# A change to a kernel

A Trainium2 kernel in raw Bass. Each change is traced through the code before it is run; then its result is given, and at the end why.

## The inputs

From the reference program:

~~~python
kernel_name = 'mk_metaformer_d2_conv_nchw128_r4_e8d652'
~~~

The reference program's inputs, by name, type and shape:

~~~text
x: float32 [8, 32, 64, 64]
L0_conv_w1_real: float32 [32, 32, 32, 32]
L0_conv_w1_imag: float32 [32, 32, 32, 32]
L0_conv_w2_real: float32 [32, 32, 32, 32]
L0_conv_w2_imag: float32 [32, 32, 32, 32]
L0_ffn_gate_w: float32 [16, 32]
L0_ffn_gate_b: float32 [16]
L0_ffn_weight1: float32 [16, 33, 128]
L0_ffn_weight2: float32 [16, 129, 32]
L1_conv_w_d: float32 [32, 32, 9]
L1_conv_b_d: float32 [32]
L1_conv_w_u: float32 [32, 32, 9]
L1_conv_b_u: float32 [32]
L1_conv_w_r: float32 [32, 32, 9]
L1_conv_b_r: float32 [32]
L1_conv_w_l: float32 [32, 32, 9]
L1_conv_b_l: float32 [32]
L1_ffn_gate_w: float32 [16, 32]
L1_ffn_gate_b: float32 [16]
L1_ffn_weight1: float32 [16, 33, 128]
L1_ffn_weight2: float32 [16, 129, 32]
~~~

## The kernel

This version passes the check below. Parts that the changes do not touch are left out, as marked.

~~~python
from contextlib import ExitStack
import numpy as np
import concourse.bass as bass
from concourse import mybir
B, C, H, W = 8, 32, 64, 64
P = 128
BL, BH = P // C, B * C // P
TOK = H * W
KY = W // 2
NE, NHID = 16, 128
Q = 4
HO = H // Q
TAPS = 9
NT = TOK // P
BANK = 512
NW = 4
WRUN = W // NW
MO = P // 2
CHAINS = ((0, 4), (4, 8))
OC = P // 2
SEEDS = ((0, 1), (1, 2))
KYC = 4
NCH = KY // KYC
X8 = H // 2 // Q
WCOLS = 2 * X8 * KYC * 2 * C
NF = BH * TOK
LN_C_EPS, LN_T_EPS = (1e-6, 1e-6), 1e-5
MASKED = -3.0e38
F32 = mybir.dt.float32
BF16 = mybir.dt.bfloat16
ALU = mybir.AluOpType
ACT = mybir.ActivationFunctionType
AX_X = mybir.AxisListType.X
def build_kernel(nc, x_in, dft, wspec, conv_w, conv_b, gate_w, gate_b, w1, w2, b2, own, out):
    with ExitStack() as ctx:
        def sb(name, shape, dt=F32):
            return ctx.enter_context(nc.sbuf_tensor(name, shape, dt))
        def sem(name):
            return ctx.enter_context(nc.semaphore(name))
        RA, RB, RCD = sb("RA", [P, NF]), sb("RB", [P, NF]), sb("RCD", [P, 2 * NF])
        RC, RD = RCD[:, 0:NF], RCD[:, NF:2 * NF]
        RE = sb("RE", [P, 3 * WCOLS])
        PS = ctx.enter_context(nc.psum_tensor("PS", [P, 8, BANK], F32))
# ... lines 44 to 80 left out
        s_df, s_dr = sem("dft_h_full"), sem("dft_h_drained")
        s_if1, s_res = sem("image_full"), sem("residual_added")
        s_pr, s_lg, s_lgd = sem("projected"), sem("logits_scaled_pool"), sem("logits_scaled_dve")
        s_ld, s_pm = sem("logits_drained"), sem("top8_of_quarter")
        s_mx, s_nm, s_rep = sem("top8_found"), sem("negmax_ready"), sem("top8_replaced")
        s_exp, s_rs, s_msk = sem("exps_ready"), sem("rsum_ready"), sem("weights_masked")
        s_ord = sem("weights_ordered")
        s_wt, s_wtd = sem("weights_turned"), sem("weights_scaled")
        s_rt, s_rr = sem("rsum_turned"), sem("rsum_row_copied")
        s_rb, s_rp = sem("rsum_spread"), sem("rsum_rep_copied")
        s_pl, s_pc = sem("pooled_full"), sem("pooled_copied")
        s_h, s_g = sem("hidden_full"), sem("gelu_done")
        s_o, s_ob = sem("experts_full"), sem("experts_biased")
        s_ot, s_os = sem("experts_turned"), sem("experts_spread")
        s_sc, s_ad = sem("scatter_full"), sem("scatter_added")
        s_ff, s_fd = sem("follower_full"), sem("follower_drained")
        s_st, s_cv = sem("state_ready"), sem("conv_ready")
        s_seed, s_arc, s_pad = sem("bias_in_bank"), sem("row_archived"), sem("state_zeroed")
        s_bits, s_arl = sem("banks_written"), sem("last_rows_archived")
        s_ph = [sem(f"columns_in{j}") for j in range(Q)]
        s_php = [sem(f"columns_in_pool{j}") for j in range(Q)]
        s_co = [sem(f"conv_out{i}") for i in range(NW)]
        s_cop = sem("conv_out_pool")
        s_x3, s_x3d, s_out = sem("conv_added_pool"), sem("conv_added_dve"), sem("stored")
        N_SET, N_PAR = 5, 7
        def blk(region, n):
            return region[:, n * P:(n + 1) * P]
        def banks(b0, nb):
            return PS[:, b0:b0 + nb, :].rearrange("p k c -> p (k c)")
        XB = RB[:, :].rearrange("p (s x z r q b) -> p s x z r q b", s=2, x=X8, z=2 * KYC, r=2, q=Q)
        Z = RCD[:, :].rearrange("p (c x w n) -> p c x w n", c=NCH, x=X8, w=2)
        V = RA[:, :].rearrange("p (c x a r n) -> p c x a r n", c=NCH, x=X8, a=2, r=2)
        V_of_b = RA[:, :].rearrange("p (c m b) -> p c m b", c=NCH, b=B)
        WR = RE[:, :].rearrange("p (s a x y n) -> p s a x y n", s=3, a=2, x=X8, y=KYC)
        imtmp = RE[:, 0:2 * 1024].rearrange("p (s n) -> p s n", s=2)
        square = RE[:, 2 * WCOLS:3 * WCOLS].rearrange("p (s n) -> p s n", s=2)
        LT = RD[:, 0:TOK].rearrange("p (t h n) -> p t h n", h=BH, t=NT)
        L = (RB[:, 0:TOK], RC[:, 0:TOK])
        L2, E = RD[:, 0:TOK], RD[:, TOK:2 * TOK]
        WTOK = RE[:, 0:WCOLS].rearrange("p (t n) -> p t n", t=NT)
        XW = RD.rearrange("p (i b o v) -> p i b o v", i=Q, b=B, o=HO)
        XV = RE[:, 0:NF].rearrange("p (j b o v) -> p j b o v", j=Q, b=B, o=HO)
        XF = RB[:, :].rearrange("p (v j b o) -> p (v j) b o", v=HO, j=Q, b=B)
        CO = RD.rearrange("p (k i w t o) -> p k i w t o", k=NW, i=Q, w=WRUN, t=BH)
        X3 = RA[:, :].rearrange("p (k t i w o) -> p k t i w o", k=NW, t=BH, i=Q, w=WRUN)
        state = RE[:, 2 * WCOLS + 3072:2 * WCOLS + 3072 + 4 * B * (HO + 2)].rearrange(
            "p (s b v) -> p s b v", s=4, b=B)
        def by_run(ap, k):
            return ap.rearrange("p (o i w) -> p i w o", o=HO, i=Q)[:, :, W - WRUN * (k + 1):W - WRUN * k, :]
        G_T1 = 0
        G_LT = (8, 12)
        LN0, EX0 = (0, 16), (8, 24)
        POOL_GROUPS = (1, 3, 5)
        LNS, EXS = (0, 13), (8, 21)
        def slot(j):
            return banks(2 * (j % 4), 2)
        def wait_drained(eng, j):
            eng.wait_ge(s_da, j // 2 + 1)
            if j >= 1:
                eng.wait_ge(s_dd, (j + 1) // 2)
        def wait_one_drained(eng, j):
            eng.wait_ge(s_dd if j % 2 else s_da, j // 2 + 1)
        def turn_slot(g):
            return banks(2 * (g % 2), 2)
        def dft_slot(g):
            return banks(4 + 2 * (g % 2), 2)
        def f1_pairs(g, i):
            o = RC.rearrange("p (t k r h) -> p t h r k", t=BH, k=KY, r=2)[:, g // 4, 16 * (g % 4):16 * (g % 4) + 16]
            return [(o, i.rearrange("p (h r k) -> p h r k", r=2, k=KY))]
        def t1_pairs(j):
            g = j - G_T1
            return [(RA[:, 1024 * g:1024 * g + 1024], slot(j))]
        def xb_pairs(c, first):
            pairs = []
            for bl in (first, first + 1):
                for q in range(Q):
                    i = PS[C * bl:C * bl + C, 2 * (c % 2):2 * (c % 2) + 2, :].rearrange(
                        "p h (z q r x) -> p q h z r x", q=Q, r=2, x=X8)
                    o = XB[C * q:C * q + C, c % 2, :, :, :, q].rearrange("p x z r (h b) -> p b h z r x", h=BH)
                    pairs.append((o[:, bl], i[:, q]))
            return pairs
        def z_bank(c, k):
            return RCD[:, 2048 * c + BANK * k:2048 * c + BANK * (k + 1)]
        def t2_pairs(c):
            pairs = []
            for bh in range(BH):
                o = RB[:, :].rearrange("p (t k b o) -> p t b k o", t=BH, k=KY, b=BL)[:, bh, :, KYC * c:KYC * c + KYC]
                i = turn_slot(c)[:, BANK * bh:BANK * (bh + 1)].rearrange("p (b y o) -> p b y o", b=BL, y=KYC)
                pairs.append((o, i))
            return pairs
        def if2_pairs(g):
            o = RD.rearrange("p (t h r k) -> p t k r h", t=BH, h=H, r=2)[:, g % 2, 8 * (g // 2):8 * (g // 2) + 8]
            return [(o, dft_slot(g).rearrange("p (k r h) -> p k r h", k=8, r=2))]
        def t3_pairs(g):
            return [(RB[:, 1024 * g:1024 * g + 1024], turn_slot(g))]
        def xw_pairs(g, i):
            i = i.rearrange("p (b o i v) -> p i b o v", b=BL, o=4, i=Q)
            return [(XW[:, k, :, 4 * (g % 4):4 * (g % 4) + 4, :].rearrange("p (b t) o v -> p t b o v", t=BH)[:, g // 4],
                     i[:, k]) for k in range(Q)]
        FED = (5, 9)
        def ln_slot(g):
            return banks(2 * (g % 4), 2)
        def lt_pair(l, j):
            g = j - G_LT[l]
            if l == 0:
                return L[0][:, 1024 * g:1024 * g + 1024], slot(j)
            return by_run(L[1], g), slot(j).rearrange("p (i w o) -> p i w o", i=Q, w=WRUN)
        def part(x, l, g):
            if l == 0:
                return x[:, 1024 * g:1024 * g + 1024]
            return x.rearrange("p (h w) -> p h w", w=W)[:, :, W - WRUN * (g + 1):W - WRUN * g]
        CW = (E, RC[:, TOK:2 * TOK])
        def logits(g):
            return LT[:, 8 * (g // 2):8 * (g // 2) + 8, g % 2, :].rearrange("p t (b e) -> p t b e", e=NE)
        def rstd_of(g):
            return rstd[:, :].rearrange("p (t h b) -> p h t b", h=BH, b=BL)[:, g % 2, 8 * (g // 2):8 * (g // 2) + 8, :]
        def centred(l, g):
            return RB[:, 1024 * (7 - g):1024 * (8 - g)] if l else RA[:, 1024 * g:1024 * g + 1024]
        def row_count(s, t):
            return 127 * (s // 2) + 63 * (s % 2) + t + 1
        def state_count(s, t, c):
            return len(CHAINS) * (row_count(s, t) - 1) + c + 1
        def seed_of(c):
            return next(i for i, (c0, c1) in enumerate(SEEDS) if c0 <= c < c1)
        def state_slot(s, u):
            return (u + 3 * (s % 2)) % 4
        def conv_bank(s, u, c):
            b0, b1 = CHAINS[c]
            c0, c1 = SEEDS[seed_of(c)]
            bank = 2 * c0 + (s + u + 1) % 2 * (c1 - c0) + c - c0
            return PS[:, bank, 0:(b1 - b0) * HO].rearrange("p (b v) -> p b v", v=HO)
        def archive_row(eng, s, q, u):
            eng.wait_ge(s_st, state_count(s, Q * q + u, len(CHAINS) - 1))
            return row_at(DST[s], s, q, u), state[:, state_slot(s, u), :, 1:1 + HO]
        def row_at(image, s, q, u):
            if s % 2:
                q, u = HO - 1 - q, Q - 1 - u
            if image is XF:
                return XF[:, Q * q + u]
            if image is XW:
                return XW[:, u, :, q, :]
            return XV[:, u, :, :, q]
        SRC, DST = (XW, XW, XV, XF), (XW, XW, XF, XF)
        MOVED = (5, 5, 4, 2)
        def on_pool(n, m):
            return m == 3 or (m == 2 and n % 2 == 0)
        def wait_columns(eng, j):
            share = sum(on_pool(j, i) for i in range(Q))
            eng.wait_ge(s_ph[j], 16 * (Q * len(MOVED) - share))
            eng.wait_ge(s_php[j], 16 * share)
        def move_rows(eng, n, mine, sems):
            o1 = HO - sum(MOVED[:n])
            o0 = o1 - MOVED[n]
            eng.wait_ge(s_arc, 63 + 63 - Q * o0)
            for j in range(Q):
                for i in range(Q):
                    if mine(j, i):
                        eng.dma_start(XV[C * i:C * i + C, j, :, o0:o1, :],
                                      XW[C * j:C * j + C, i, :, o0:o1, :]).then_inc(sems[j], 16)
        def move_columns(eng, v0, v1, mine, done):
            k = NW - 1 - v0 // (HO // NW)
            w0 = Q * v0 % WRUN
            eng.wait_ge(s_arl, 63 - Q * v0)
            for i in range(Q):
                for bl in range(BL):
                    if mine(i, bl):
                        eng.dma_start(CO[C * bl:C * bl + C, k, i, w0:w0 + Q * (v1 - v0)],
                                      XF[C * i:C * i + C, Q * v0:Q * v1, BH * bl:BH * bl + BH, :]
                                      ).then_inc(done, 16)
        def add_conv(eng, k, bh, done):
            eng.tensor_tensor(X3[:, k, bh], CO[:, k, :, :, bh], by_run(RC[:, TOK * bh:TOK * (bh + 1)], k),
                              ALU.add).then_inc(done, 1)
        block = ctx.enter_context(nc.Block())
        @block.sync
        def _(sp):
            for g in range(8):
                sp.dma_start(RA[:, 1024 * g:1024 * g + 1024], x_in[:, 1024 * g:1024 * g + 1024]).then_inc(s_x[g], 16)
            for c in range(2):
                sp.dma_start(RE[:, WCOLS * c:WCOLS * (c + 1)], wspec[c]).then_inc(s_wc[c], 16)
            for o, i in ((conv_sb, conv_w), (convb_sb, conv_b), (gate_sb, gate_w), (gateb_sb, gate_b),
                         (w2_sb, w2), (b2_sb, b2), (own_sb, own)):
                sp.dma_start(o[:], i).then_inc(s_par, 16)
            sp.dma_start(w1_sb[:], w1[0]).then_inc(s_w1[0], 16)
            for c in range(2, NCH):
                if c == 2:
                    sp.wait_ge(s_sum, 8)
                else:
                    sp.wait_ge(s_mix, 4 * (c - 2))
                sp.dma_start(RE[:, WCOLS * (c % 3):WCOLS * (c % 3 + 1)], wspec[c]).then_inc(s_wc[c % 3], 16)
            sp.wait_ge(s_t0, NCH)
            sp.wait_ge(s_t1, NCH)
            sp.dma_start(RC, x_in).then_inc(s_xr, 16)
            sp.wait_ge(s_h, 1)
            sp.dma_start(w1_sb[:], w1[1]).then_inc(s_w1[1], 16)
            for n in range(len(MOVED)):
                move_rows(sp, n, lambda j, i: n < len(MOVED) - 1 or not on_pool(j, i), s_ph)
            for k in range(3):
                move_columns(sp, 12 - 4 * k, 16 - 4 * k, lambda i, bl: True, s_co[k])
            move_columns(sp, 0, 4, lambda i, bl: not on_pool(i, bl), s_co[3])
            for i in range(2 * NW):
                halves = out.rearrange("p (k t a n) -> p k a t n", k=NW, t=BH, a=2)
                done = RA[:, :].rearrange("p (k t a n) -> p k a t n", k=NW, t=BH, a=2)
                sp.wait_ge(s_ad, 16 + 2 * (i + 1))
                sp.dma_start(halves[:, i // 2, i % 2], done[:, i // 2, i % 2]).then_inc(s_out, 16)
            sp.wait_ge(s_out, 16 * 2 * NW)
        @block.gpsimd
        def _(pool):
            pool.memset(RB[:, :], 0.0).then_inc(s_zero, 1)
            def gate_groups(l):
                for g in range(7):
                    if g in POOL_GROUPS:
                        pool.wait_ge(s_xc, 8 * l + g + 1)
                        pool.wait_ge(s_sum, EX0[l] + g - 1)
                        xc = centred(l, g)
                        pool.tensor_tensor(square[:, 1, 0:1024], xc, xc, ALU.mult).then_inc(s_sqp, 1)
                    if g >= 1:
                        pool.wait_ge(s_rec, EX0[l] + g)
                        pool.tensor_tensor(logits(g - 1), logits(g - 1),
                                           rstd_of(g - 1).unsqueeze(3).to_broadcast([P, 8, BL, NE]),
                                           ALU.mult).then_inc(s_lg, 1)
            gate_groups(0)
            pool.memset(state, 0.0).then_inc(s_pad, 1)
            def archive(s, q, u):
                o, i = archive_row(pool, s, q, u)
                pool.tensor_copy(o, i).then_inc(s_arc, 1)
            for s in range(3):
                if s == 2:
                    move_rows(pool, len(MOVED) - 1, on_pool, s_php)
                    wait_columns(pool, 0)
                    pool.tensor_copy(XF[:, 0], XV[:, 0, :, :, 0])
                for r in range(1, H):
                    archive(s, r // Q, r % Q)
            for k in range(NW - 2):
                pool.wait_ge(s_co[k], 16 * Q * BL)
                for bh in range(BH):
                    add_conv(pool, k, bh, s_x3)
            move_columns(pool, 0, 4, on_pool, s_cop)
            gate_groups(1)
        @block.tensor
        def _(pe):
            def group(j, ins, rhs):
                for n, lhs in enumerate(ins):
                    if rhs is None:
                        m = pe.transpose(blk(slot(j), n), lhs, ident)
                    else:
                        m = pe.matmul(blk(slot(j), n), lhs, rhs, start=True, stop=True)
                m.then_inc(s_full, 1)
            def centre_group(ln, g):
                if ln == 0:
                    pe.wait_ge(s_x[g], 16)
                else:
                    pe.wait_ge(s_ad, 2 * g + 2 if g < 2 else 16)
                if g >= 4:
                    pe.wait_ge(s_fd, 8 * ln + g - 3)
                for n in range(8):
                    if ln == 0:
                        src = blk(RA, 8 * g + n)
                    else:
                        first = 1024 * g + BANK * (n // Q)
                        src = RC[:, first + n % Q:first + BANK:Q]
                    m = pe.matmul(blk(ln_slot(g), n), src, centre, start=True, stop=True)
                m.then_inc(s_cen, 1)
            def norm_tokens(ln, follow):
                def follower(g):
                    pe.wait_ge(s_nrm, 8 * ln + g + 1)
                    follow(g).then_inc(s_ff, 1)
                if ln == 1:
                    follower(0)
                for g in range(2 * ln, 4):
                    centre_group(ln, g)
                for g in range(ln, 8):
                    follower(g)
                    if 1 <= g < 5:
                        centre_group(ln, g + 3)
            def keep_warm(bank, n):
                for _ in range(n):
                    pe.matmul(PS[:, bank, 0:P], warm[:, :], warm[:, :], start=True, stop=True)
            pe.wait_ge(s_set, N_SET)
            keep_warm(7, 42)
            pe.wait_ge(s_dft, 16)
            def dft_w(g):
                for n in range(8):
                    m = pe.matmul(blk(ln_slot(g), n), blk(RD, 8 * g + n), fwd_w, start=True, stop=True)
                return m
            norm_tokens(0, dft_w)
            pe.wait_ge(s_fd, 8)
            pe.wait_ge(s_par, 16 * N_PAR)
            for l in range(2):
                m = pe.matmul(PS[:, 6 + l, 0:BL * NE], centre, gate_sb[:, l, :], start=True, stop=True)
            m.then_inc(s_gp, 1)
            for g in range(8):
                if g == 3:
                    pe.wait_ge(s_gpc, 1)
                if g >= 4:
                    wait_one_drained(pe, G_T1 + g - 4)
                group(G_T1 + g, [blk(RC, 8 * g + n) for n in range(8)], None)
            def spectrum(c):
                if c == 0:
                    wait_one_drained(pe, G_T1 + 4)
                    keep_warm(0, 20)
                    wait_drained(pe, G_T1 + 7)
                if c >= 2:
                    pe.wait_ge(s_xbd, c - 1)
                    pe.wait_ge(s_xba, c - 1)
                for bh in range(BH):
                    for y in range(KYC):
                        m = pe.matmul(blk(PS[:, 2 * (c % 2) + bh, :], y), blk(RA, bh * KY + c * KYC + y), fwd_h,
                                      start=True, stop=True)
                m.then_inc(s_f2, 1)
            def mix(c):
# ... lines 391 to 393 left out
                for k in range(4):
                    if c >= 1:
                        pe.wait_ge(s_md if k < 2 else s_ma, 2 * (c - 1) + k % 2 + 1)
                    for n in range(8):
                        x, y = divmod(8 * k + n, KYC)
# ... lines 399 to 411 left out
            for c in range(NCH):
                if c == 0:
                    pe.wait_ge(s_xbd, NCH)
                    pe.wait_ge(s_xba, NCH)
                pe.wait_ge(s_md, 2 * NCH if c else 2)
                pe.wait_ge(s_ma, 2 * NCH if c else 2)
                for w, full, read in ((1, s_t1, s_tmp), (0, s_t0, s_comb)):
                    if c >= 2:
# ... lines 420 to 424 left out
            def turn(g, ins):
                for n, lhs in enumerate(ins):
                    m = pe.transpose(blk(turn_slot(g), n), lhs, ident)
                m.then_inc(s_tf, 1)
            def turn_spectrum(c):
                pe.wait_ge(s_comb, max(c + 1, NCH - 1))
                if c >= 2:
                    pe.wait_ge(s_td, c - 1)
                turn(c, [V_of_b[:, c, :, b] for b in range(B)])
            def dft_h(g):
                pe.wait_ge(s_td, 2 * (g // 2) + 2)
                if g >= 2:
                    pe.wait_ge(s_dr, g - 1)
                for n in range(8):
                    m = pe.matmul(blk(dft_slot(g), n), blk(RB, KY * (g % 2) + 8 * (g // 2) + n), inv_h,
                                  start=True, stop=True)
                m.then_inc(s_df, 1)
# ... lines 442 to 450 left out
            def turn_image(g):
                if g == 0:
                    pe.wait_ge(s_dr, 7)
                if g == 4:
                    pe.wait_ge(s_dr, 8)
                pe.wait_ge(s_td, 8 + max(g - 1, 0))
                turn(g, [blk(RD, 8 * g + n) for n in range(8)])
            def dft_w_back(g):
                pe.wait_ge(s_td, 8 + g + 1)
                if g < 2:
                    pe.wait_ge(s_dr, 7 + g)
                else:
                    pe.wait_ge(s_res, g - 1)
                for n in range(8):
                    m = pe.matmul(blk(dft_slot(g), n), blk(RB, 8 * g + n), inv_w, start=True, stop=True)
                m.then_inc(s_if1, 1)
# ... lines 467 to 472 left out
            def experts(l):
# ... lines 474 to 478 left out
                if l == 1:
                    pe.wait_ge(s_st, state_count(3, H - 1, len(CHAINS) - 1))
                for g in range(8):
                    if l == 1:
                        if g < 4:
                            pe.wait_ge(s_x3, 2 * (g // 2) + 2)
                        else:
                            pe.wait_ge(s_x3d, g - 3)
                    if g >= 2:
                        pe.wait_ge(s_xc, 8 * l + g - 1)
                    for n in range(8):
                        t, bh = 8 * (g // 2) + n, g % 2
                        src = blk(RC, bh * NT + t) if l == 0 else blk(RA, 8 * g + n)
                        m = pe.matmul(PS[:, 4 * (g % 2) + n // 2, 192 * (n % 2):192 * (n % 2) + 192], src,
                                      proj[:, l, :], start=True, stop=True)
                    m.then_inc(s_pr, 1)
                for g in range(4):
                    if g < 3:
                        pe.wait_ge(s_lg, 6 * l + 2 * g + 2)
                    else:
                        pe.wait_ge(s_lgd, 2 * l + 2)
                    if g % 2 == 0:
# ... lines 501 to 506 left out
                def pool_tokens(g):
                    pe.wait_ge(s_wtd, 4 * l + g + 1)
                    for t in range(8 * g, 8 * g + 8):
                        for bh in range(BH):
                            xc = blk(centred(l, 2 * (t // 8) + bh), t % 8)
                            for a in range(2):
                                own_rows = slice(MO * a, MO * (a + 1))
                                own_cols = slice(MO * bh + 2 * NE * a, MO * bh + 2 * NE * (a + 1))
                                m = pe.matmul(PS[own_rows, 4 + bh, own_cols], xc[:, own_rows], WTOK[:, t, own_cols],
                                              start=(t == 0), stop=(t == NT - 1))
                    return m
                for g in range(4):
                    pe.wait_ge(s_ord if l else s_msk, g + 1)
                    if g >= 2:
                        pe.wait_ge(s_wtd, 4 * l + g - 1)
                    for n in range(8):
                        m = pe.transpose(blk(banks(2 * (g % 2), 2), n), blk(CW[l], 8 * g + n), ident)
                    m.then_inc(s_wt, 1)
                    if g < 2:
                        keep_warm(7, 14)
                    if g == 1 + 2 * l:
                        pe.wait_ge(s_rr, l + 1)
                        pe.matmul(PS[0:C, 7, 0:P], ones[:, :], rs_row[:, :], start=True, stop=True).then_inc(s_rb, 1)
                    if g >= 1:
                        pool_tokens(g - 1)
                pool_tokens(3).then_inc(s_pl, 1)
                keep_warm(3, 16)
                pe.wait_ge(s_pc, l + 1)
                pe.wait_ge(s_w1[l], 16)
                for e in range(NE):
                    for a in range(2):
                        units = slice(MO * a, MO * (a + 1))
                        m = pe.matmul(PS[units, 6, B * e:B * e + B], w1_sb[:, e, units], pooled[:, :, e],
                                      start=True, stop=True)
# ... lines 541 to 552 left out
                for k in range(16):
                    if k >= 4:
                        pe.wait_ge(s_ad, 16 * l + k - 3)
                    if l == 0:
                        bh, ch = divmod(k, 8)
                    else:
                        ch, bh = divmod(k, 2)
                    rhs = CW[l][:, ch * BANK:(ch + 1) * BANK]
                    pe.matmul(PS[:, 4 + k % 4, :], espread[:, BL * bh:BL * bh + BL, :].rearrange("p b o -> p (b o)"), rhs,
                              start=True, stop=True).then_inc(s_sc, 1)
                    if l == 0 and k in FED:
                        centre_group(1, FED.index(k))
            experts(0)
            def turn_rows(g):
                for n in range(8):
                    bl, hb = divmod(n, 2)
                    m = pe.transpose(blk(ln_slot(g), n), blk(RA, 8 * g + BL * hb + bl), ident)
                return m
            norm_tokens(1, turn_rows)
            pe.wait_ge(s_fd, 16)
            pe.wait_ge(s_pad, 1)
            for bank in range(2 * len(CHAINS)):
                m = pe.matmul(PS[:, bank, 0:P], warm[:, :], warm[:, :], start=True, stop=True)
            m.then_inc(s_bits, 1)
            for s in range(4):
                def step(q, u):
                    for c, (b0, b1) in enumerate(CHAINS):
                        pe.wait_ge(s_st, state_count(s, Q * q + u - 1, c))
                        if c == SEEDS[seed_of(c)][0]:
                            pe.wait_ge(s_seed, len(SEEDS) * (63 * s + Q * q + u - 1) + seed_of(c) + 1)
                        for d in range(3):
                            prev = state[:, state_slot(s, u - 1), b0:b1, d:d + HO]
                            for o in range(0, P, OC):
                                m = pe.matmul(conv_bank(s, u, c)[o:o + OC], conv_sb[:, s, d, o:o + OC], prev,
                                              start=False, stop=(d == 2), skip_group_check=True)
                        m.then_inc(s_cv, 1)
                for r in range(1, H):
                    step(r // Q, r % Q)
            experts(1)
        @block.scalar
        def _(act):
            act.dma_start(dft_sb[:], dft).then_inc(s_dft, 16)
            def root(n, first, width, eps):
                act.wait_ge(s_sum, n + 1)
                act.activation(std[:, first:first + width], sums[:, first:first + width], ACT.Sqrt, bias=eps,
                               scale=1.0 / C).then_inc(s_std, 1)
            def norm_tokens(ln, pairs):
                def drain_follower(g):
                    act.wait_ge(s_ff, 8 * ln + g + 1)
                    for o, i in pairs(g, ln_slot(g)):
                        m = act.copy(o, i)
                    m.then_inc(s_fd, 1)
                for g in range(8):
                    if g == 4 - 2 * ln:
                        drain_follower(0)
                    if g >= 4:
                        drain_follower(g - 3)
                    act.wait_ge(s_cen, 8 * ln + g + 1)
                    if LN0[ln] + g >= 2:
                        act.wait_ge(s_sum, LN0[ln] + g - 1)
                    act.activation(square[:, g % 2, 0:1024], ln_slot(g), ACT.Square).then_inc(s_sq, 1)
                    if ln == 1 and g < 2:
                        root(LN0[1] + g, 32 * g, 32, eps_sb[:, 0:1])
                    elif g >= 1 + 2 * ln:
                        root(LN0[ln] + g - 1, 32 * (g - 1), 32, eps_sb[:, 0:1])
                root(LN0[ln] + 7, 224, 32, eps_sb[:, 0:1])
                for g in range(5, 8):
                    drain_follower(g)
            def drain(j, pairs):
                act.wait_ge(s_full, j + 1)
                for o, i in pairs(j):
                    m = act.copy(o, i)
                m.then_inc(s_da, 1)
            act.wait_ge(s_set, N_SET)
            norm_tokens(0, f1_pairs)
            for j in range(G_T1, G_T1 + 8, 2):
                drain(j, t1_pairs)
            def spread(c):
                act.wait_ge(s_f2, c + 1)
                if c == 0:
                    act.wait_ge(s_zero, 1)
                if c >= 2:
                    act.wait_ge(s_mix, 4 * (c - 1))
                for o, i in xb_pairs(c, 2):
                    m = act.copy(o, i)
                m.then_inc(s_xba, 1)
# ... lines 639 to 645 left out
            for c in range(NCH):
# ... lines 647 to 649 left out
                act.copy(imtmp[:, c % 2, :], banks(4 * (c % 2) + 2, 2)).then_inc(s_tmp, 1)
            for first, pairs in ((0, t2_pairs), (8, t3_pairs)):
                for g in range(8):
                    act.wait_ge(s_tf, first + g + 1)
                    for o, i in pairs(g):
                        m = act.copy(o, i)
                    m.then_inc(s_td, 1)
            def experts(l):
                for g in range(8):
                    act.wait_ge(s_pr, 8 * l + g + 1)
                    xc = PS[:, 4 * (g % 2):4 * (g % 2) + 4, 0:384].rearrange("p k (j n) -> p k j n", j=2)[:, :, :, 0:P]
                    t0, bh = 8 * (g // 2), g % 2
                    raw = PS[:, 4 * (g % 2):4 * (g % 2) + 4, 0:384].rearrange("p k (j n) -> p k j n", j=2)[:, :, :, P:]
                    act.copy(LT[:, t0:t0 + 8, bh, :].rearrange("p (k j) n -> p k j n", j=2), raw)
                    if g not in POOL_GROUPS:
                        act.wait_ge(s_sum, EX0[l] + g - 1)
                        act.activation(square[:, g % 2, 0:1024].rearrange("p (k j n) -> p k j n", k=4, j=2), xc,
                                       ACT.Square).then_inc(s_sq, 1)
                    act.copy(centred(l, g).rearrange("p (k j n) -> p k j n", k=4, j=2), xc).then_inc(s_xc, 1)
                    if g >= 1:
                        root(EX0[l] + g - 1, 32 * (g - 1), 32, eps_sb[:, 1:2])
                root(EX0[l] + 7, 224, 32, eps_sb[:, 1:2])
                for j in range(G_LT[l], G_LT[l] + 4):
                    act.wait_ge(s_full, j + 1)
                    o, i = lt_pair(l, j)
                    act.activation(o, i, ACT.Identity, bias=gateb_sb[:, l:l + 1]).then_inc(s_ld, 1)
                act.wait_ge(s_nm, l + 1)
                act.activation(E, L[l], ACT.Exp, bias=negmax[:, :], accum_out=expsum[:, :]).then_inc(s_exp, 1)
                if l == 1:
                    for k in range(NW):
                        act.wait_ge(s_msk, 4 + k + 1)
                        act.copy(CW[1][:, 1024 * k:1024 * k + 1024].rearrange("p (i w o) -> p i w o", i=Q, w=WRUN),
                                 by_run(E, k)).then_inc(s_ord, 1)
                        if k == 0:
                            act.wait_ge(s_rt, l + 1)
                            act.copy(rs_row[:, :], PS[0:1, 6, 0:P]).then_inc(s_rr, 1)
                else:
                    act.wait_ge(s_rt, l + 1)
                    act.copy(rs_row[:, :], PS[0:1, 6, 0:P]).then_inc(s_rr, 1)
                act.wait_ge(s_rb, l + 1)
                act.copy(rs_rep[:, :], PS[0:C, 7, 0:P]).then_inc(s_rp, 1)
                act.wait_ge(s_h, l + 1)
                act.activation(hid[:, :, :].rearrange("p e b -> p (e b)"), PS[:, 6, 0:P], ACT.Gelu).then_inc(s_g, 1)
            act.wait_ge(s_par, 16 * N_PAR)
            experts(0)
            norm_tokens(1, xw_pairs)
            def seed(s, u, i):
                c0, c1 = SEEDS[i]
                n = (CHAINS[c0][1] - CHAINS[c0][0]) * HO
                first = 2 * c0 + (s + u + 1) % 2 * (c1 - c0)
                banks_of = PS[:, first:first + c1 - c0, 0:n]
                act.copy(banks_of, convb_sb[:, s:s + 1].unsqueeze(2).to_broadcast([P, c1 - c0, n])).then_inc(s_seed, 1)
            act.wait_ge(s_bits, 1)
            for u in (1, 2):
                for i in range(len(SEEDS)):
                    seed(0, u, i)
            for s in range(4):
                def step(q, u, after):
                    if after < 4:
                        for i, (c0, c1) in enumerate(SEEDS):
                            act.wait_ge(s_st, state_count(s, Q * q + u, c1 - 1))
                            seed(after, u if after == s else u - 1, i)
                    if s == 3:
                        o, i = archive_row(act, s, q, u)
                        act.copy(o, i).then_inc(s_arl, 1)
                for r in range(1, H):
                    step(r // Q, r % Q, s if r < H - 2 else s + 1)
            experts(1)
        @block.vector
        def _(dve):
            dve.memset(eps_sb[:, 0:1], LN_C_EPS[0]).then_inc(s_set, 1)
            dve.memset(eps_sb[:, 1:2], LN_T_EPS).then_inc(s_set, 1)
            dve.memset(ones[:, :], 1.0).then_inc(s_set, 1)
            dve.memset(pooled[C:C + 1, :, :], 1.0).then_inc(s_set, 1)
            dve.memset(warm[:, :], 0.0).then_inc(s_set, 1)
            def norm_tokens(ln):
                def total(g):
                    dve.wait_ge(s_sq, LNS[ln] + g + 1)
                    dve.tensor_reduce(sums[:, 32 * g:32 * g + 32],
                                      square[:, g % 2, 0:1024].rearrange("p (a c) -> p a c", c=C), AX_X,
                                      ALU.add).then_inc(s_sum, 1)
                def norm(g):
                    r = rstd[:, 32 * g:32 * g + 32]
                    dve.wait_ge(s_std, LN0[ln] + g + 1)
                    dve.reciprocal(r, std[:, 32 * g:32 * g + 32]).then_inc(s_rec, 1)
                    dve.wait_ge(s_rec, LN0[ln] + g + 1)
                    if ln == 0:
                        m = dve.tensor_tensor(RD[:, 1024 * g:1024 * g + 1024].rearrange("p (a c) -> p a c", c=C),
                                              ln_slot(g).rearrange("p (a c) -> p a c", c=C),
                                              r.unsqueeze(2).to_broadcast([P, 32, C]), ALU.mult)
                    else:
                        for hb in range(2):
                            k = slice(BANK * hb, BANK * (hb + 1))
                            m = dve.tensor_tensor(
                                RA[:, 1024 * g:1024 * g + 1024][:, k].rearrange("p (b j c) -> p j b c", b=BL, j=Q),
                                ln_slot(g)[:, k].rearrange("p (j b c) -> p j b c", b=BL, j=Q),
                                r[:, 16 * hb:16 * hb + 16].rearrange("p (j b) -> p j b", b=BL).unsqueeze(3)
                                .to_broadcast([P, Q, BL, C]), ALU.mult)
                    m.then_inc(s_nrm, 1)
                def add_experts(first, last):
                    for k in range(first, last):
                        x2 = RC[:, BANK * k:BANK * (k + 1)]
                        dve.wait_ge(s_sc, k + 1)
                        dve.tensor_tensor(x2, PS[:, 4 + k % 4, :], x2, ALU.add).then_inc(s_ad, 1)
                if ln == 0:
                    total(0)
                    total(1)
                    norm(0)
                    total(2)
                    norm(1)
                    total(3)
                    norm(2)
                else:
                    add_experts(0, FED[0] + 1)
                    total(0)
                    add_experts(FED[0] + 1, FED[1] + 1)
                    norm(0)
                    total(1)
                    add_experts(FED[1] + 1, 16)
                    norm(1)
                    total(2)
                    total(3)
                    norm(2)
                for g in range(3, 8):
                    if g < 7:
                        total(g + 1)
                    norm(g)
            def drain(j, pairs):
                dve.wait_ge(s_full, j + 1)
                for o, i in pairs(j):
                    m = dve.tensor_copy(o, i)
                m.then_inc(s_dd, 1)
            norm_tokens(0)
            dve.wait_ge(s_gp, 1)
            dve.tensor_copy(proj[:, :, P:], PS[:, 6:8, 0:BL * NE]).then_inc(s_gpc, 1)
            for j in range(G_T1 + 1, G_T1 + 8, 2):
                drain(j, t1_pairs)
            def spread(c):
                dve.wait_ge(s_f2, c + 1)
                if c == 0:
                    dve.wait_ge(s_zero, 1)
                if c >= 2:
                    dve.wait_ge(s_mix, 4 * (c - 1))
                for o, i in xb_pairs(c, 0):
                    m = dve.tensor_copy(o, i)
                m.then_inc(s_xbd, 1)
            spread(0)
            for c in range(NCH):
# ... lines 798 to 821 left out
            def experts(l):
                def total(g):
                    if g in POOL_GROUPS:
                        dve.wait_ge(s_sqp, 3 * l + g // 2 + 1)
                    else:
                        dve.wait_ge(s_sq, EXS[l] + (g + 1) // 2 + 1)
                    dve.tensor_reduce(sums[:, 32 * g:32 * g + 32],
                                      square[:, g % 2, 0:1024].rearrange("p (a c) -> p a c", c=C), AX_X,
                                      ALU.add).then_inc(s_sum, 1)
                def scale(g):
                    dve.wait_ge(s_std, EX0[l] + g + 1)
                    dve.reciprocal(rstd_of(g), std[:, 32 * g:32 * g + 32].rearrange("p (t b) -> p t b", b=BL)
                                   ).then_inc(s_rec, 1)
                    if g >= 6:
                        dve.wait_ge(s_rec, EX0[l] + g + 1)
                        dve.tensor_tensor(logits(g), logits(g), rstd_of(g).unsqueeze(3).to_broadcast([P, 8, BL, NE]),
                                          ALU.mult).then_inc(s_lgd, 1)
                if l == 1:
                    dve.wait_ge(s_co[NW - 2], 16 * Q * BL)
                    add_conv(dve, NW - 2, 0, s_x3d)
                    add_conv(dve, NW - 2, 1, s_x3d)
                total(0)
                for g in range(8):
# ... lines 845 to 847 left out
                    if l == 1 and g == 2:
                        share = sum(on_pool(i, bl) for i in range(Q) for bl in range(BL))
                        dve.wait_ge(s_cop, 16 * share)
                        dve.wait_ge(s_co[NW - 1], 16 * (Q * BL - share))
                        add_conv(dve, NW - 1, 0, s_x3d)
                        add_conv(dve, NW - 1, 1, s_x3d)
# ... lines 854 to 864 left out
                def mask(g):
                    left, chosen = (part(x, l, g) for x in (L2, E))
                    dve.scalar_tensor_tensor(out=chosen, in0=left, scalar=MASKED / 2, in1=chosen,
                                             op0=ALU.is_le, op1=ALU.mult).then_inc(s_msk, 1)
                def weigh(g):
                    dve.wait_ge(s_wt, 4 * l + g + 1)
                    dve.tensor_tensor(WTOK[:, 8 * g:8 * g + 8, :].rearrange("p t (b e) -> p (t b) e", e=NE),
                                      banks(2 * (g % 2), 2).rearrange("p (a e) -> p a e", e=NE),
                                      rstd[:, 64 * g:64 * g + 64].unsqueeze(2).to_broadcast([P, 64, NE]),
                                      ALU.mult).then_inc(s_wtd, 1)
# ... lines 875 to 895 left out
                dve.tensor_tensor(eout[:, :, :].rearrange("p b e -> p e b"),
                                  PS[0:C, 7, 0:P].rearrange("p (e b) -> p e b", b=B),
                                  b2_sb[:, l, :].unsqueeze(2).to_broadcast([C, NE, B]), ALU.add).then_inc(s_ob, 1)
                dve.wait_ge(s_ot, l + 1)
                dve.scalar_tensor_tensor(out=espread[:, :, :],
                                         in0=PS[:, 4, 0:C].unsqueeze(1).to_broadcast([P, B, C]),
                                         scalar=rsum[:, :], in1=own_sb[:, :].unsqueeze(2).to_broadcast([P, B, C]),
                                         op0=ALU.mult, op1=ALU.mult).then_inc(s_os, 1)
                if l == 1:
                    for k in range(16):
                        dve.wait_ge(s_sc, 16 + k + 1)
                        run, half, bh = k // 4, k // 2 % 2, k % 2
                        x4 = RA[:, 2048 * run + 1024 * bh + BANK * half:2048 * run + 1024 * bh + BANK * (half + 1)]
                        dve.tensor_tensor(x4, PS[:, 4 + k % 4, :], x4, ALU.add).then_inc(s_ad, 1)
            experts(0)
            norm_tokens(1)
            for s in range(4):
                if s % 2 == 0:
                    if s == 0:
                        dve.wait_ge(s_pad, 1)
                        dve.wait_ge(s_fd, 16)
                    else:
                        wait_columns(dve, 0)
                    for b0, b1 in CHAINS:
                        dve.tensor_copy(state[:, 0, b0:b1, 1:1 + HO], row_at(SRC[s], s, 0, 0)[:, b0:b1, :]).then_inc(s_st, 1)
                else:
                    dve.wait_ge(s_arc, 63 * (s - 1) + 62)
                def step(q, u):
                    for c, (b0, b1) in enumerate(CHAINS):
                        r = Q * q + u
                        dve.wait_ge(s_cv, len(CHAINS) * (63 * s + r - 1) + c + 1)
                        if c == 0 and s == 3 and r > Q:
                            dve.wait_ge(s_arl, r - Q)
                        elif c == 0 and 63 * s + r > Q:
                            dve.wait_ge(s_arc, 63 * s + r - Q)
                        dve.scalar_tensor_tensor(out=state[:, state_slot(s, u), b0:b1, 1:1 + HO], in0=conv_bank(s, u, c),
                                                 scalar=0.0, in1=row_at(SRC[s], s, q, u)[:, b0:b1, :],
                                                 op0=ALU.max, op1=ALU.add).then_inc(s_st, 1)
# ... lines 934 to 938 left out
def dft_tables():
    f = np.float64
    centre = np.eye(P, dtype=f) - np.kron(np.eye(BL), np.full((C, C), 1.0 / C))
    w, ky = np.arange(W), np.arange(KY)
    a = 2 * np.pi * np.outer(w, ky) / W
    fwd_w = np.kron(np.eye(2), np.concatenate([np.cos(a), -np.sin(a)], 1) / W)
# ... lines 945 to 957 left out
def banded(w):
    m = np.zeros((Q, C, 3, Q, C), w.dtype)
    for d in range(3):
        for i in range(Q):
            for j in range(Q):
                k = Q * (d - 1) + i - j + TAPS // 2
                if 0 <= k < TAPS:
                    m[i, :, d, j, :] = w[:, :, k].T
    return m.reshape(P, 3, P)
def kernel(**inputs):
    import concourse.bacc as bacc
    from concourse.bass_utils import run_bass_kernel_spmd
    a = {k: np.asarray(v) for k, v in inputs.items()}
    x = a["x"].reshape(BH, BL, C, TOK).transpose(1, 2, 0, 3).reshape(P, NF)
    ws = np.stack([np.stack([a[f"L0_conv_w{n}_{p}"] for p in ("real", "imag")]) for n in (1, 2)])
    ws = ws.reshape(2, 2, C, C, Q, X8, NCH, KYC).transpose(6, 4, 2, 0, 5, 7, 1, 3).reshape(NCH, P, WCOLS)
    conv_w = np.stack([banded(a[f"L1_conv_w_{s}"]) for s in "durl"], 1)
    conv_b = np.stack([np.tile(a[f"L1_conv_b_{s}"], Q) for s in "durl"], 1)
# ... lines 976 to 979 left out
    gate_b = np.stack([np.tile(a[f"L{l}_ffn_gate_b"], B) for l in range(2)], 1)
# ... lines 981 to 988 left out
    args = [nc.dram_tensor(k, v.shape, F32, kind="ExternalInput").ap() for k, v in arrays.items()]
    args.append(nc.dram_tensor("out", (P, NF), F32, kind="ExternalOutput").ap())
# ... lines 991 to 996 left out
~~~

## The check

Each version is built for the chip and then run in the instruction-level simulator with its race detector on. The run must end, and the outputs must be finite and agree with the reference within bounds. A version can fail by a data race, a semaphore race, a deadlock, NaN or inf, wrong values, a read of memory that it has not written, or a refusal by the build. The simulator fills memory that was never written with NaN and refuses most reads of bytes that still belong to an earlier tile. The race detector takes semaphore waits and drains, with what follows from them, as order. Queue order serves between TensorE's matmuls and transposes, except in the row-tile case below; on another engine it does not order a compute instruction's write after an earlier compute instruction's read, whatever the distance. It also counts as data races, when nothing orders them, two engines on one PSUM bank and 32-partition quadrant, reads included; two matmuls from different row tiles of one tiling mode into one bank and quadrant; and two Pool instructions in which different Q7 cores both read or both write the same 16 partitions, the cores being counted from each operand's start partition. A wait on an engine's compute instruction covers its earlier compute instructions. Most reads of SBUF or PSUM bytes last written under another tensor's name are refused, padding included.

## Change 1, to the kernel above

~~~diff
--- before.py
+++ after.py
@@ -93,7 +93,7 @@
         s_o, s_ob = sem("experts_full"), sem("experts_biased")
         s_ot, s_os = sem("experts_turned"), sem("experts_spread")
         s_sc, s_ad = sem("scatter_full"), sem("scatter_added")
-        s_ff, s_fd = sem("follower_full"), sem("follower_drained")
+        s_ff, s_fd, s_fdd = sem("follower_full"), sem("follower_drained"), sem("last_half_drained_dve")
         s_st, s_cv = sem("state_ready"), sem("conv_ready")
         s_seed, s_arc, s_pad = sem("bias_in_bank"), sem("row_archived"), sem("state_zeroed")
         s_bits, s_arl = sem("banks_written"), sem("last_rows_archived")
@@ -146,7 +146,8 @@
             return banks(4 + 2 * (g % 2), 2)
         def f1_pairs(g, i):
             o = RC.rearrange("p (t k r h) -> p t h r k", t=BH, k=KY, r=2)[:, g // 4, 16 * (g % 4):16 * (g % 4) + 16]
-            return [(o, i.rearrange("p (h r k) -> p h r k", r=2, k=KY))]
+            i = i.rearrange("p (h r k) -> p h r k", r=2, k=KY)
+            return [(o[:, h:h + 8], i[:, h:h + 8]) for h in (0, 8)] if g == 7 else [(o, i)]
         def t1_pairs(j):
             g = j - G_T1
             return [(RA[:, 1024 * g:1024 * g + 1024], slot(j))]
@@ -277,12 +278,15 @@
             for k in range(3):
                 move_columns(sp, 12 - 4 * k, 16 - 4 * k, lambda i, bl: True, s_co[k])
             move_columns(sp, 0, 4, lambda i, bl: not on_pool(i, bl), s_co[3])
-            for i in range(2 * NW):
-                halves = out.rearrange("p (k t a n) -> p k a t n", k=NW, t=BH, a=2)
-                done = RA[:, :].rearrange("p (k t a n) -> p k a t n", k=NW, t=BH, a=2)
+            halves = out.rearrange("p (k t a n) -> p k a t n", k=NW, t=BH, a=2)
+            done = RA[:, :].rearrange("p (k t a n) -> p k a t n", k=NW, t=BH, a=2)
+            for i in range(2 * NW - 1):
                 sp.wait_ge(s_ad, 16 + 2 * (i + 1))
                 sp.dma_start(halves[:, i // 2, i % 2], done[:, i // 2, i % 2]).then_inc(s_out, 16)
-            sp.wait_ge(s_out, 16 * 2 * NW)
+            for t in range(BH):
+                sp.wait_ge(s_ad, 16 + 4 * NW - 1 + t)
+                sp.dma_start(halves[:, NW - 1, 1, t], done[:, NW - 1, 1, t]).then_inc(s_out, 16)
+            sp.wait_ge(s_out, 16 * (2 * NW + 1))
         @block.gpsimd
         def _(pool):
             pool.memset(RB[:, :], 0.0).then_inc(s_zero, 1)
@@ -364,6 +368,7 @@
                 return m
             norm_tokens(0, dft_w)
             pe.wait_ge(s_fd, 8)
+            pe.wait_ge(s_fdd, 1)
             pe.wait_ge(s_par, 16 * N_PAR)
             for l in range(2):
                 m = pe.matmul(PS[:, 6 + l, 0:BL * NE], centre, gate_sb[:, l, :], start=True, stop=True)
@@ -522,7 +527,7 @@
                     for n in range(8):
                         m = pe.transpose(blk(banks(2 * (g % 2), 2), n), blk(CW[l], 8 * g + n), ident)
                     m.then_inc(s_wt, 1)
-                    if g < 2:
+                    if g < 2 - l:
                         keep_warm(7, 14)
                     if g == 1 + 2 * l:
                         pe.wait_ge(s_rr, l + 1)
@@ -570,6 +575,7 @@
                 return m
             norm_tokens(1, turn_rows)
             pe.wait_ge(s_fd, 16)
+            pe.wait_ge(s_fdd, 2)
             pe.wait_ge(s_pad, 1)
             for bank in range(2 * len(CHAINS)):
                 m = pe.matmul(PS[:, bank, 0:P], warm[:, :], warm[:, :], start=True, stop=True)
@@ -599,7 +605,8 @@
             def norm_tokens(ln, pairs):
                 def drain_follower(g):
                     act.wait_ge(s_ff, 8 * ln + g + 1)
-                    for o, i in pairs(g, ln_slot(g)):
+                    moves = pairs(g, ln_slot(g))
+                    for o, i in moves[:len(moves) // 2] if g == 7 else moves:
                         m = act.copy(o, i)
                     m.then_inc(s_fd, 1)
                 for g in range(8):
@@ -722,7 +729,7 @@
             dve.memset(ones[:, :], 1.0).then_inc(s_set, 1)
             dve.memset(pooled[C:C + 1, :, :], 1.0).then_inc(s_set, 1)
             dve.memset(warm[:, :], 0.0).then_inc(s_set, 1)
-            def norm_tokens(ln):
+            def norm_tokens(ln, pairs):
                 def total(g):
                     dve.wait_ge(s_sq, LNS[ln] + g + 1)
                     dve.tensor_reduce(sums[:, 32 * g:32 * g + 32],
@@ -774,12 +781,17 @@
                     if g < 7:
                         total(g + 1)
                     norm(g)
+                dve.wait_ge(s_ff, 8 * ln + 8)
+                moves = pairs(7, ln_slot(7))
+                for o, i in moves[len(moves) // 2:]:
+                    m = dve.tensor_copy(o, i)
+                m.then_inc(s_fdd, 1)
             def drain(j, pairs):
                 dve.wait_ge(s_full, j + 1)
                 for o, i in pairs(j):
                     m = dve.tensor_copy(o, i)
                 m.then_inc(s_dd, 1)
-            norm_tokens(0)
+            norm_tokens(0, f1_pairs)
             dve.wait_ge(s_gp, 1)
             dve.tensor_copy(proj[:, :, P:], PS[:, 6:8, 0:BL * NE]).then_inc(s_gpc, 1)
             for j in range(G_T1 + 1, G_T1 + 8, 2):
@@ -908,12 +920,13 @@
                         x4 = RA[:, 2048 * run + 1024 * bh + BANK * half:2048 * run + 1024 * bh + BANK * (half + 1)]
                         dve.tensor_tensor(x4, PS[:, 4 + k % 4, :], x4, ALU.add).then_inc(s_ad, 1)
             experts(0)
-            norm_tokens(1)
+            norm_tokens(1, xw_pairs)
             for s in range(4):
                 if s % 2 == 0:
                     if s == 0:
                         dve.wait_ge(s_pad, 1)
                         dve.wait_ge(s_fd, 16)
+                        dve.wait_ge(s_fdd, 2)
                     else:
                         wait_columns(dve, 0)
                     for b0, b1 in CHAINS:
~~~

### Trace

1. Hunks in order.
- New semaphore `s_fdd`.
- `f1_pairs` returns two pairs at g = 7, rows h 0..7 and 8..15; source is `ln_slot(7)`, destination RC.
- The stores become seven halves plus two quarters, on `s_ad` and `s_out`.
- PE waits `s_fdd` at 1 before the gate matmuls into banks 6 and 7.
- `keep_warm(7, 14)` runs for `g < 2 - l`.
- PE waits `s_fdd` at 2 before the bank-writing matmuls ahead of the convolution.
- ACT's `drain_follower(7)` copies only the first half of the pairs.
- DVE's `norm_tokens` gets `pairs` and ends by copying the second half, incrementing `s_fdd`; both calls pass the function.
- DVE waits `s_fdd` at 2 before the first state copy.

2. `f1_pairs` at g = 7. `i` is 1024 columns viewed as (h r k) with r = 2 and k = 32, so one h is 64 columns and h = 16 in total. `i[:, 0:8]` is columns 0..511 and `i[:, 8:16]` is columns 512..1023. `ln_slot(7)` is `banks(2 * (7 % 4), 2)`, banks 6 and 7, so the halves are bank 6 and bank 7 exactly. `o` is indexed down to p, h, r, k with 16 rows, and `o[:, h:h + 8]` matches in shape. The two destinations are disjoint h positions of RC.

3. The layer 0 use. `moves` has length 2. ACT copies `moves[:1]`, bank 6, and increments `s_fd` to 8. DVE waits `s_ff` at 8 and copies `moves[1:]`, bank 7. Do the two engines meet in one bank? They use different banks, so concurrent reads are legal. Does DVE wait for something it must itself supply? The PE's `follower(7)` waits `s_nrm` at 8, and `norm(7)` has already been issued on DVE before the new wait. No cycle arises.

4. Overwrite of bank 7 and reads of RC after layer 0. The gate matmuls write banks 6 and 7 after `pe.wait_ge(s_fd, 8)` and `pe.wait_ge(s_fdd, 1)`. The transposes of `blk(RC, 8 * g + n)` come later on the same queue, behind both waits. Both the bank and the RC reads are covered.

5. The stores. For i = 0..6 the waits are 18, 20, ..., 30. The last two wait for 16 + 16 - 1 + t, which is 31 and 32. On DVE, k = 14 gives run 3, half 1, bh 0 and brings `s_ad` to 31; k = 15 gives bh 1 and brings it to 32. The view `(k t a n)` puts `done[:, 3, 1, 0]` at 6144 + 512 and `done[:, 3, 1, 1]` at 6144 + 1024 + 512, the same offsets as `x4`. The DMAs number 7 + 2 = 9, and the final wait is 16 * 9 = 144. Only the full total is waited on. This hunk closes.

6. `keep_warm`. At l = 0, g 0 and 1 keep it; at l = 1 only g = 0 does. The matmuls write zeros into bank 7 with `start=True`, carry no increment and are named by no wait. The later `rs_row` matmul into bank 7 has `start=True` itself. Its removal at l = 1, g = 1 affects nothing that is read.

7. The layer 1 use. Does `xw_pairs(7, ...)` also divide by bank? Its line is `i = i.rearrange("p (b o i v) -> p i b o v", b=BL, o=4, i=Q)`. With b = 4, o = 4, i = 4 the remaining v is 16. Strides in columns are b 256, o 64, i 16, v 1. The returned list has one pair per k in `range(Q)`, with source `i[:, k]`.

8. Columns of each pair: k = 0 reads 0..15, 64..79, ..., with b = 2 and 3 starting at columns 512 and 768. Its last run is 960..975. k = 3 reads 48..63, 112..127, ..., up to 1008..1023. Each k therefore reads from bank 6 (b = 0, 1) and from bank 7 (b = 2, 3). The list has four entries: ACT takes k = 0, 1, and DVE takes k = 2, 3. Both engines read both banks on all 128 partitions, so all four quadrants are shared. The elements are disjoint, but the bank and quadrant are the same.

9. Is there an order between them? ACT: `act.wait_ge(s_ff, 8 * ln + g + 1)`, that is 16, then two copies, then `s_fd` to 16. DVE: `dve.wait_ge(s_ff, 8 * ln + 8)`, also 16, then two `tensor_copy`, then `s_fdd` to 2. The DVE wait on `s_fd` at 16 stands after `norm_tokens(1, xw_pairs)` returns, hence after its copies. ACT has no wait on `s_fdd`; its next wait is `s_bits` at 1, after its copies.

10. Could an older chain order them? DVE's `norm(7)` waits `s_std` from `root(LN0[ln] + 7, ...)`, which ACT issues before `drain_follower(5)`, 6 and 7. That puts an earlier ACT instruction before DVE, not ACT's copies of group 7. In the other direction, `s_nrm` at 16 leads through PE to `s_ff` at 16, which precedes both copies and separates neither. The same PE increment releases both engines, so nothing orders the pair.

11. Consequence. The Trainium skill page on PSUM says that ScalarE and VectorE reading one bank and quadrant together is a collision, read against read included, even at disjoint columns. The check counts exactly this as a data race. It depends on missing order, so timing does not rescue it.

12. Remaining places. The destinations in XW for k = 0, 1 and k = 2, 3 are disjoint first indices of XW, so SBUF writes do not overlap. Operands are legal: DVE reads one fp32 tensor from PSUM and writes SBUF. PE waits `s_fd` 16 and `s_fdd` 2 before writing banks 0..3, and the DVE state copy reads XW after both. Pool's archives into XW wait for `s_st`, which follows. `s_fdd` has one incrementing engine, in program order, so its values 1 and 2 are unambiguous. Left out lines of `experts` and `mix` do not lie between the two copies.

13. Weighing. Layer 0 divides cleanly by bank, and the stores, waits and warm-up trim hold. The layer 1 split divides by k, which interleaves inside banks 6 and 7, and ACT and DVE read them unordered after `s_ff` reaches 16. No deadlock or wrong shape is met before it. The forecast is a data race in the form of a PSUM bank conflict between `act.copy` and `dve.tensor_copy` on `ln_slot(7)` in `norm_tokens(1, xw_pairs)`.

Verdict before the run: it fails with a data race (chance of passing: 4 in 100).

### Result

The version failed with a data race.

~~~text
PsumBankConflict: PSUM bank conflict (core 0): Activation READ(PS) and the earlier DVE READ(PS) both use PSUM bank 6, partitions 0-31, and nothing orders them: the earlier instruction is DVE instruction #242 and engine Activation is only synchronized with DVE instructions through #240.
Prior Instruction I-9401 : DVE TensorCopy out=[dt.float32@RCD_set+14784:[[16384, 128], [512, 4], [1, 64]]] in=[dt.float32@PS_set+3120:[[4096, 128], [64, 16], [1, 16]]]  update:S[last_half_drained_dve]++1
Current Instruction I-7782 : ACT TensorCopy wait:S[follower_full]>=16 out=[dt.float32@RCD_set+8640:[[16384, 128], [512, 4], [1, 64]]] in=[dt.float32@PS_set+3072:[[4096, 128], [64, 16], [1, 16]]] 
~~~

## Trying a fix

Steps 7 to 10 found it: PS+3072 in I-7782 is ACT's k = 0, PS+3120 in I-9401 is DVE's k = 3, both touching bank 6. At g = 7, `xw_pairs` must list bank 6's b = 0, 1 before bank 7's b = 2, 3; `f1_pairs` already divides so.

~~~diff
--- before.py
+++ after.py
@@ -177,6 +177,7 @@
         def xw_pairs(g, i):
             i = i.rearrange("p (b o i v) -> p i b o v", b=BL, o=4, i=Q)
-            return [(XW[:, k, :, 4 * (g % 4):4 * (g % 4) + 4, :].rearrange("p (b t) o v -> p t b o v", t=BH)[:, g // 4],
-                     i[:, k]) for k in range(Q)]
+            cuts = (slice(0, 2), slice(2, 4)) if g == 7 else (slice(0, BL),)
+            return [(XW[:, k, :, 4 * (g % 4):4 * (g % 4) + 4, :].rearrange("p (b t) o v -> p t b o v", t=BH)[:, g // 4, b],
+                     i[:, k, b]) for b in cuts for k in range(Q)]
         FED = (5, 9)
         def ln_slot(g):
~~~

The list at g = 7 has eight pairs. ACT takes the first four, columns 0..511 in bank 6, and DVE the last four in bank 7. Destinations stay disjoint by b, and both engines still increment once, after their last copy. DVE now also writes XW at k = 0 and 1, but its wait on `s_ff` at 16 follows the experts' uses of that region. The main remaining risk is a fault hidden later in the run. Chance of passing: 93 in 100.

The patched version passed the check.

The run confirms that, with group 7 divided by bank, the check finds no fault left; the patched version was not run on a chip. It cures the fault, adds no wait and leaves the two engines' copies unordered, now on different banks; in return each makes four smaller copies there instead of two. `f1_pairs` needs no mending. The forecast's remark on the experts' uses of that region rests partly on left-out lines. No run tested the store, `keep_warm` or layer 0 hunks alone.

## Why change 1 failed

The deciding rule is that two engines on one PSUM bank and quadrant need an order, reads included. It stands in the check and in the Trainium skill on PSUM, where ScalarE reads against VectorE reads raised the collision and returned wrong data. On a chip the copies could therefore return wrong data wherever the two reads overlap in time. Before the change ACT alone drained group 7, so no second engine read those banks then.

The trace in hindsight. Steps 8 and 9 decided it, and the run of change 1 bears them out. The recounts hold: last run 960..975 for k = 0 and 1008..1023 for k = 3; store waits 31 and 32; nine stores for 144. The patched version keeps the store, `keep_warm` and `s_fdd` edits and the layer 0 split of steps 2 to 6, and its pass accepts them together under the check, not one by one. The race verdict rested on no left-out line.

To carry over. When a PSUM drain on the same partitions is divided between ScalarE and VectorE by halving a list of access patterns, and nothing orders the two engines' copies, compute the columns of every entry for each function passed in: a list that divides by bank for one caller may interleave inside both banks for another.
